# A change to a kernel

A Trainium2 kernel in raw Bass. Each change is traced through the code before it is run; then its result is given, and at the end why.

## The inputs

From the reference program:

~~~python
kernel_name = 'mk_decoder_preln_d2_seqx_r8_d6f03a'
~~~

The reference program's inputs, by name, type and shape:

~~~text
x: float32 [32, 56, 128]
ctx_1024: float32 [32, 1500, 128]
L0_attn_Wq: float32 [128, 128]
L0_attn_Wk: float32 [128, 128]
L0_attn_Wv: float32 [128, 128]
L0_attn_rel_table: float32 [255, 16]
L0_attn_gamma: float32 [128]
L0_attn_beta: float32 [128]
L0_xattn_Wq: float32 [128, 1024]
L0_xattn_bq: float32 [1024]
L0_xattn_Wk: float32 [128, 1024]
L0_xattn_bk: float32 [1024]
L0_xattn_Wv: float32 [128, 1024]
L0_xattn_bv: float32 [1024]
L0_xattn_Wo: float32 [1024, 128]
L0_xattn_bo: float32 [128]
L0_ffn_Wg: float32 [128, 8]
L0_ffn_W1: float32 [8, 128, 512]
L0_ffn_b1: float32 [8, 512]
L0_ffn_W2: float32 [8, 512, 128]
L0_ffn_b2: float32 [8, 128]
L1_attn_k1: float32 [16, 128]
L1_attn_k2: float32 [16, 128]
L1_attn_k3: float32 [16, 128]
L1_attn_a1: float32 [16, 64, 1]
L1_attn_a2: float32 [16, 64, 1]
L1_attn_b1: float32 [16, 64, 1]
L1_attn_b2: float32 [16, 64, 1]
L1_attn_c: float32 [16, 64, 1]
L1_attn_value_weight: float32 [16, 128, 64]
L1_attn_output_weight: float32 [16, 128, 64]
L1_xattn_Wq: float32 [128, 128]
L1_xattn_Wk: float32 [128, 128]
L1_xattn_Wv: float32 [128, 128]
L1_xattn_Wo: float32 [128, 128]
L1_ffn_shared_gate: float32 [256, 128]
L1_ffn_shared_up: float32 [256, 128]
L1_ffn_shared_down: float32 [128, 256]
L1_ffn_gate_w: float32 [8, 128, 256]
L1_ffn_up_w: float32 [8, 128, 256]
L1_ffn_down_w: float32 [8, 256, 128]
L1_ffn_router_w: float32 [8, 128]
L1_ffn_routing_bias: float32 [8]
~~~

## The kernel

This version passes the check below. Parts that the changes do not touch are left out, as marked.

~~~python
import numpy as np
import concourse.bass as bass
from contextlib import ExitStack
from concourse import mybir
ALU = mybir.AluOpType
ACT = mybir.ActivationFunctionType
F32 = mybir.dt.float32
BF16 = mybir.dt.bfloat16
F16 = mybir.dt.float16
AX = mybir.AxisListType.X
B, S, D, H = 32, 56, 128, 16
NT = 16
TP = NT * 128
# ... lines 14 to 20 left out
    def wait_ge(self, sem, n):
        if self.had.get(id(sem), 0) < n:
            self.had[id(sem)] = n
            self.e.wait_ge(sem, n)
class Signal:
    def __init__(self, sem, base, step):
        self.sem, self.base, self.step = sem, base, step
    def __call__(self, n):
        return self.sem, self.base + self.step * n
class Stage:
    def __init__(self, **parts):
        self.parts = parts
    def run(self, engine, e, w):
        if engine in self.parts:
            self.parts[engine](e, w)
def decoder(nc, a, out):
    with ExitStack() as ctx:
# ... lines 38 to 40 left out
        def signal(name, total, step=1):
            if name not in sems:
                sems[name] = [ctx.enter_context(nc.semaphore(name)), 0]
            s = Signal(sems[name][0], sems[name][1], step)
            sems[name][1] += total * step
            return s
        ps = ctx.enter_context(nc.psum_tensor("ps", [128, 8, 512], F32))
        XR = sb("XR", [128, NT, D])
        ident = sb("ident", [128, 128])
        XT = [sb("XT0", [128, TP]), sb("XT1", [128, TP])]
# ... lines 51 to 57 left out
        def mem(n, dt=F32):
            w = n if dt == F32 else (n + 1) // 2
            place["used"] += w
            assert place["used"] <= ARENA_WORDS, place["used"]
            o = place["used"] - w if place["low"] else ARENA_WORDS - place["used"]
            v = ARENA[:, o:o + w]
            return v if dt == F32 else v.bitcast(dt)
# ... lines 65 to 86 left out
        def ln_turn(e, w, k, t, bk, free):
            n = 16 * k + t
            w.wait_ge(*id_in(1))
            if free[bk]:
                w.wait_ge(*free[bk])
            w.wait_ge(*ln_x(n + 1))
            e.transpose(ps[:, bk, 0:128], xn[:, n % 4, :], ident[:, :]).then_inc(ln_t.sem, 1)
            free[bk] = ln_out(n + 1)
        def ln_copy(e, w, k, t, bk):
            n = 16 * k + t
            w.wait_ge(*ln_t(n + 1))
            e.copy(XT[k % 2][:, 128 * t:128 * t + 128], ps[:, bk, 0:128]).then_inc(ln_out.sem, 1)
        def final_dve(e, w, k, t):
            ln_stats(e, w, k, t)
            if t:
# ... lines 102 to 117 stand in the diff
            w.wait_ge(*xr_zero(1))
            for h in range(2):
                e.dma_start(XR[64 * h:64 * h + S, :, :], xv[h]).then_inc(x_in.sem, 16)
            e.dma_start(ident[:, :], a["c_ident"]).then_inc(id_in.sem, 16)
        def first_pool(e, w):
            e.memset(XR[:, :, :], 0.0).then_inc(xr_zero.sem, 1)
# ... lines 124 to 136 left out
        def l0_attn():
# ... lines 138 to 152 left out
            xT = XT[0]
# ... lines 154 to 175 left out
            def load(e, w):
# ... lines 177 to 187 left out
            def prep_pool(e, w):
                e.memset(bT[0:112, :, :], 0.0).then_inc(bias_zero.sem, 1)
            def pe(e, w):
                def scores(t):
# ... lines 192 to 196 left out
                    for r in range(2):
                        rows = slice(64 * r, 64 * r + 64)
# ... lines 199 to 399 left out
        def l0_xattn():
# ... lines 401 to 438 left out
            def prep_pool(e, w):
                e.memset(one1[0:1, :], 1.0).then_inc(one_set.sem, 1)
                e.memset(E, 0.0).then_inc(pad_zero.sem, 1)
# ... lines 442 to 446 left out
            def pe(e, w):
# ... lines 448 to 471 left out
                def scores(t):
# ... lines 473 to 478 left out
                    for c in range(8):
                        for b in range(2):
                            for r in range(2):
                                rows = slice(64 * r, 64 * r + 64)
# ... lines 483 to 486 left out
                def turn(t):
                    w.wait_ge(*divided(t + 1))
                    for g in range(2):
                        w.wait_ge(*free[T_BANK + g])
                        for k in range(4):
                            m = e.transpose(ps[:, T_BANK + g, 128 * k:128 * k + 128],
                                            E[:, t % 3, 4 * g + k].rearrange("p r k -> p (r k)"), ident[:, :])
                        m.then_inc(turned.sem, 1)
                        free[T_BANK + g] = p_cp(2 * t + g + 1)
# ... lines 496 to 628 left out
            def pool(e, w):
                w.wait_ge(*xb_cp(1))
                for t in range(NT):
                    e.tensor_tensor(XR[:, t, :], XR[:, t, :], xb, ALU.add).then_inc(added.sem, 1)
                for t in range(NT + 1):
                    if t < NT:
# ... lines 635 to 637 left out
                        e.tensor_tensor(Ei, Ei, rc[:, i].rearrange("p c r -> p (c r)").unsqueeze(2).broadcast_to([128, 16, 56]),
                                        ALU.mult).then_inc(divided.sem, 1)
                    if t >= 1:
# ... lines 641 to 809 stand in the diff
            def prep_pool(e, w):
                e.memset(oneb, 1.0).then_inc(ones_set.sem, 1)
            def prep_dve(e, w):
                w.wait_ge(*f0_in(len(loads)))
# ... lines 814 to 864 stand in the diff
                e.tensor_tensor(G, L, b8(t2), ALU.subtract).then_inc(gates.sem, 1)
                w.wait_ge(*gate_exp(1))
                e.tensor_reduce(t2, G, AX, ALU.add).then_inc(gates.sem, 1)
                w.wait_ge(*gates(3))
# ... lines 869 to 880 stand in the diff
                w.wait_ge(*kept(4))
                e.tensor_tensor(K1, K1, K2, ALU.add).then_inc(kept.sem, 1)
                e.tensor_tensor(t8, M1, M2, ALU.add).then_inc(weigh.sem, 1)
                w.wait_ge(*weigh(1))
                e.tensor_tensor(t8, t8, G, ALU.mult).then_inc(weigh.sem, 1)
                w.wait_ge(*weigh(2))
                e.tensor_reduce(t3, t8, AX, ALU.add).then_inc(weigh.sem, 1)
                w.wait_ge(*weigh(3))
                e.tensor_scalar(t3, t3, 1e-9, None, ALU.add).then_inc(weigh.sem, 1)
# ... lines 890 to 915 stand in the diff
            ow = mem(1024).rearrange("p (c n) -> p c n", c=8)
            k3 = mem(48)
            tri = mem(128)
# ... lines 919 to 921 left out
            A_, C_, ar, ai = (spare[:, i] for i in range(4))
# ... lines 923 to 928 left out
            xT = XT[1]
            p = "L1_attn_"
            loads = [(vw, a[p + "value_weight"]), (ow, a[p + "output_weight"]), (k3, a[p + "k123"]),
                     (tri, a["c_tri"]), (nv, a["c_n"])]
            row = lambda n: a[p + n].rearrange("(o n) -> o n", o=1).broadcast_to([128, 1024])
            a1_in, a2_in = signal("a1_in", len(loads), 16), signal("a2_in", 5, 16)
            angle, sine, total = signal("angle", 10), signal("sine", 2), signal("total", 4)
# ... lines 936 to 942 left out
            h16 = lambda v: v.rearrange("p (h k) -> p h k", h=16)
            wide = lambda v: v.unsqueeze(2).broadcast_to([128, 16, 64])
            def load(e, w):
# ... lines 946 to 956 stand in the diff
                if r > 1:
                    return
                if part == 0:
                    w.wait_ge(*a1_in(len(loads)))
                    w.wait_ge(*a2_in(3 + 2 * r))
                    e.scalar_tensor_tensor(ar, A_, nv, ar, ALU.mult, ALU.add).then_inc(angle.sem, 1)
                    w.wait_ge(*angle(5 * r + 1))
                    e.tensor_scalar(ai, ar, 1.0 / TWO_PI, 12582912.0, ALU.mult, ALU.add).then_inc(angle.sem, 1)
# ... lines 965 to 978 left out
            def chore_act(e, w, i):
# ... lines 980 to 984 left out
            def pe(e, w):
# ... lines 986 to 1008 left out
                def turn(t):
                    w.wait_ge(*o_add(t + 1))
                    for hf in range(2):
                        if free[5 + hf]:
                            w.wait_ge(*free[5 + hf])
                        for c in range(4):
                            k = 4 * hf + c
                            m = e.transpose(ps[:, 5 + hf, 128 * c:128 * c + 128], O[:, t % 2, 128 * k:128 * k + 128], ident[:, :])
                        m.then_inc(turned.sem, 1)
                        free[5 + hf] = o_cp(2 * t + hf + 1)
# ... lines 1019 to 1114 left out
            def pool(e, w):
                between = stages[4].parts["between"]
                for t in range(NT + 3):
                    stages[4].parts["early_pool"](e, w, t, ("total",))
                    u = t - 1
                    if 0 <= u < NT:
# ... lines 1121 to 1124 left out
                        e.tensor_tensor(h16(O2), h16(Vs[:, u % 3]), wide(z[:, u % 3, 16:32]), ALU.mult).then_inc(o2_mul.sem, 1)
                        w.wait_ge(*o_mul(u + 1))
                        w.wait_ge(*o2_mul(u + 1))
                        e.tensor_tensor(O[:, u % 2], O[:, u % 2], O2, ALU.add).then_inc(o_add.sem, 1)
# ... lines 1129 to 1131 left out
                        between.append(ln_inv(64 + t - 3 + 1))
                    if t < 4:
                        stages[4].parts["chore_pool"](e, w, t)
# ... lines 1135 to 1141 stand in the diff
            hm = mem(2)
            cos, sin = mem(SK), mem(SK)
            cq, sq = mem(64), mem(64)
# ... lines 1145 to 1168 left out
            Y = mem(128)
            YT = mem(2 * 128).rearrange("p (i n) -> p i n", i=2)
            xT = XT[0]
            p = "L1_xattn_"
            loads = [(wq, a[p + "WqT"]), (wqr, a[p + "WqRT"]), (wk, a[p + "WkT"]), (wv, a[p + "WvT"]), (wo, a[p + "WoT"]),
# ... lines 1174 to 1248 left out
            def order():
# ... lines 1250 to 1334 left out
            def sp_step(e, w, step):
                kind, b = step[:2]
                if kind == "query" and b in (0, 3):
# ... lines 1338 to 1344 left out
                    D = QD[:, :, sl]
# ... lines 1346 to 1353 left out
                elif kind == "stack":
# ... lines 1355 to 1357 left out
                    D = KD[b % 2]
# ... lines 1359 to 1367 left out
            def sp(e, w):
                for r in (48, 112):
                    dst, src = ones(KSb, r)
                    e.dma_start(dst, src).then_inc(c2_in.sem, 16)
                pace = None
                for step in order():
                    if step[0] == "score":
                        pace = scored(2 * (NK * step[1] + step[2]) + 2)
                    elif step[0] in ("write", "stack", "fetch") and pace:
                        w.wait_ge(*pace)
                    sp_step(e, w, step)
# ... lines 1379 to 1566 left out
            def dve(e, w):
                w.wait_ge(*c1_in(len(loads)))
                for step in order():
                    dve_step(e, w, step)
# ... lines 1571 to 1573 left out
            def act_step(e, w, step):
# ... lines 1575 to 1597 left out
                elif kind == "score":
# ... lines 1599 to 1602 left out
                    for h in range(2):
                        w.wait_ge(*scored(2 * n + h + 1))
                        e.activation(Pb[0:KT, n % NP_, 448 * h:448 * h + 448], ps[0:KT, b1[h], 0:448], ACT.Exp,
                                     bias=0.0, scale=1.0).then_inc(exped.sem, 1)
# ... lines 1607 to 1684 left out
            return Stage(load=load, chore_pool=chore_pool, between=between, early_sp=early_sp, early_pe=early_pe, early_dve=early_dve,
                         early_act=early_act, early_pool=early_pool, sp=sp, pe=pe, dve=dve, act=act, pool=pool,
                         end=lambda: [ln_t(96), ln_x(96), ln_out(96), ln_inv(96), joined(NT)])
        def l1_ffn():
            wr, rb = mem(8), mem(8)
            wg = mem(9 * 256).rearrange("p (e f) -> p e f", e=9)
# ... lines 1691 to 1700 stand in the diff
                     (rb, a[p + "routing_bias"].rearrange("(o n) -> o n", o=1).broadcast_to([128, 8])),
                     (wg[:, 0:8], a[p + "gate_w"].rearrange("e d f -> d e f")),
                     (wu[:, 0:8], a[p + "up_w"].rearrange("e d f -> d e f")),
                     (wg[:, 8], a[p + "shared_gateT"]), (wu[:, 8], a[p + "shared_upT"]),
# ... lines 1705 to 1762 stand in the diff
                    for mark in stages[k - 1].parts["end"]():
                        w.wait_ge(*mark)
                if k == 5:
                    s.run("load" if engine == "sp" else "prep_" + engine, e, w)
                elif k + 1 < 5 and engine != "dve":
                    stages[k + 1].run("load" if engine == "sp" else "prep_" + engine, e, w)
                s.run(engine, e, w)
        def on_sync(e):
            w = Waits(e)
            first_sp(e, w)
            stages[0].run("load", e, w)
# ... lines 1774 to 1783 stand in the diff
            program("pe", e, w)
        def on_vector(e):
            w = Waits(e)
# ... lines 1787 to 1833 left out
def kernel(**inputs):
# ... lines 1835 to 1842 left out
    for n in ("Wq", "Wk", "Wv", "rel_table", "gamma", "beta"):
        d["L0_attn_" + n] = g["L0_attn_" + n]
    for n in ("Wq", "Wk", "Wv", "Wo", "bo"):
# ... lines 1846 to 1853 stand in the diff
    d["L1_attn_k123"] = _np.concatenate([g["L1_attn_k1"], g["L1_attn_k2"], g["L1_attn_k3"]], 0).T
    for n in ("a1", "a2", "b1", "b2", "c"):
        d["L1_attn_" + n] = g["L1_attn_" + n].reshape(1024)
    row = _np.arange(128)
    row = 16 * (row % 8) + 8 * (row // 32 % 2) + 4 * (row // 64) + row // 8 % 4
    for n in ("Wv", "Wo"):
        d["L1_xattn_" + n + "T"] = g["L1_xattn_" + n].T
    for n in ("Wq", "Wk"):
        d["L1_xattn_" + n + "T"] = g["L1_xattn_" + n][row].T
# ... lines 1863 to 1879 left out
~~~

## The check

Each version is built for the chip and then run in the instruction-level simulator with its race detector on. The run must end, and the outputs must be finite and agree with the reference within bounds. A version can fail by a data race, a semaphore race, a deadlock, NaN or inf, wrong values, a read of memory that it has not written, or a refusal by the build. The simulator fills memory that was never written with NaN and refuses most reads of bytes that still belong to an earlier tile.

## Change 1, to the kernel above

~~~diff
--- before.py
+++ after.py
@@ -102,16 +102,16 @@
                 ln_scale(e, w, k, t - 1)
             if t == NT - 1:
                 ln_scale(e, w, k, t)
-        def final_pe(e, w, k, t, free):
+        def final_pe(e, w, k, t, free, banks=(7, 7)):
             if t:
-                ln_turn(e, w, k, t - 1, 7, free)
+                ln_turn(e, w, k, t - 1, banks[(t - 1) % 2], free)
             if t == NT - 1:
-                ln_turn(e, w, k, t, 7, free)
-        def final_act(e, w, k, t):
+                ln_turn(e, w, k, t, banks[t % 2], free)
+        def final_act(e, w, k, t, banks=(7, 7)):
             if t:
-                ln_copy(e, w, k, t - 1, 7)
+                ln_copy(e, w, k, t - 1, banks[(t - 1) % 2])
             if t == NT - 1:
-                ln_copy(e, w, k, t, 7)
+                ln_copy(e, w, k, t, banks[t % 2])
         free = [None] * 8
         def first_sp(e, w):
             xv = a["x"].rearrange("(t h) s d -> h s t d", h=2)
@@ -641,169 +641,277 @@
                         ln_power(e, w, 2, t - 1)
             return Stage(load=load, prep_pool=prep_pool, prep_dve=prep_dve, pe=pe, dve=dve, act=act, pool=pool,
                          end=lambda: [ln_t(48), ln_x(48), ln_out(48), ln_inv(48)])
-        def top2(e, w, L, M, t1, t8, L2, rev, best, key):
+        def one_hot(e, w, cur, M, t1, t8, rev, best, c):
             b8 = lambda v: v.unsqueeze(2).broadcast_to([128, NT, 8])
-            r8 = rev.unsqueeze(1).broadcast_to([128, NT, 8])
-            cur, c = L, key
-            for k in range(2):
-                e.tensor_reduce(t1, cur, AX, ALU.max).then_inc(best.sem, 1)
-                w.wait_ge(*best(c + 1))
-                e.tensor_tensor(t8, cur, b8(t1), ALU.is_equal).then_inc(best.sem, 1)
-                w.wait_ge(*best(c + 2))
-                e.tensor_tensor(t8, t8, r8, ALU.mult).then_inc(best.sem, 1)
-                w.wait_ge(*best(c + 3))
-                e.tensor_reduce(t1, t8, AX, ALU.max).then_inc(best.sem, 1)
-                w.wait_ge(*best(c + 4))
-                e.tensor_tensor(M[k], t8, b8(t1), ALU.is_equal).then_inc(best.sem, 1)
-                w.wait_ge(*best(c + 5))
-                c += 5
-                if k == 0:
-                    e.tensor_scalar(t8, M[0], -3e38, None, ALU.mult).then_inc(best.sem, 1)
-                    w.wait_ge(*best(c + 1))
-                    e.tensor_tensor(L2, t8, L, ALU.add).then_inc(best.sem, 1)
-                    w.wait_ge(*best(c + 2))
-                    cur, c = L2, c + 2
+            e.tensor_reduce(t1, cur, AX, ALU.max).then_inc(best.sem, 1)
+            w.wait_ge(*best(c + 1))
+            e.tensor_tensor(t8, cur, b8(t1), ALU.is_equal).then_inc(best.sem, 1)
+            w.wait_ge(*best(c + 2))
+            e.tensor_tensor(t8, t8, rev.unsqueeze(1).broadcast_to([128, NT, 8]), ALU.mult).then_inc(best.sem, 1)
+            w.wait_ge(*best(c + 3))
+            e.tensor_reduce(t1, t8, AX, ALU.max).then_inc(best.sem, 1)
+            w.wait_ge(*best(c + 4))
+            e.tensor_tensor(M, t8, b8(t1), ALU.is_equal).then_inc(best.sem, 1)
+            w.wait_ge(*best(c + 5))
+        def top1(e, w, L, M, t1, t8, L2, rev, best):
+            one_hot(e, w, L, M, t1, t8, rev, best, 0)
+            e.tensor_scalar(t8, M, -3e38, None, ALU.mult).then_inc(best.sem, 1)
+            w.wait_ge(*best(6))
+            e.tensor_tensor(L2, t8, L, ALU.add).then_inc(best.sem, 1)
+            w.wait_ge(*best(7))
         def small8(n):
             return [mem(NT * 8).rearrange("p (t e) -> p t e", t=NT) for _ in range(n)]
-        def experts(xT, ne, nchunk, up, down, hT, W, bias, gate, sg, weighted, chore, hidden_zero):
-            jobs = [(x, n) for n in range(4) for x in range(ne)]
+        WD = nc.dram_tensor("token_weights", [2, 8, TP], F32, kind="Internal").ap()
+        NY = 8
+        def experts(xT, order, nchunk, up, down, bias, gate, W, final, due, mid_pe, mid_dve, chores):
+            ne = len(order)
+            K = 4 * ne
+            lead = ne - 8
             per = nchunk * (2 if gate else 1)
-            up_mm, gated = signal("up_mm", len(jobs) * per), signal("gated", len(jobs) * nchunk)
-            hidden, down_mm = signal("hidden", len(jobs) * nchunk if gate else 0), signal("down_mm", len(jobs))
-            summed = signal("ffn_sum", len(jobs) * 4)
+            hT = mem(2 * nchunk * 448).rearrange("p (i c n) -> p i c n", i=2, c=nchunk)
+            Y = mem(NY * 448).rearrange("p (i n) -> p i n", i=NY)
+            acc = mem(2 * 512).rearrange("p (i n) -> p i n", i=2)
+            wT = mem(128)
+            sg = mem(2 * 448).rearrange("p (i n) -> p i n", i=2) if gate else None
+            WB = mem(8 * 512).rearrange("p (x n) -> p x n", x=8)
+            wd = WD[1 if gate else 0]
+            up_mm, gated = signal("up_mm", K * per), signal("gated", K * nchunk)
+            hidden, down_mm = signal("hidden", K * nchunk if gate else 0), signal("down_mm", K)
+            y_cp, scaled, summed = signal("y_cp", K), signal("scaled", K), signal("ffn_sum", K - 4)
+            acc_zero, acc_turn, acc_add = signal("acc_zero", 1), signal("acc_turn", 4), signal("acc_add", 4)
+            weighed, w_turn, w_cp, wd_out = signal("weighed", 1), signal("w_turn", 1), signal("w_cp", 1), signal("wd_out", 1, 16)
+            wb_in = [signal("wb_in%d" % g, 4, 16) for g in range(4)]
+            real = lambda v: v.rearrange("p (b s) -> p b s", b=8)[:, :, 0:56]
+            dense = lambda v: v.rearrange("p (b s) -> p b s", b=8)
+            def used(j):
+                n, i = divmod(j, ne)
+                return summed(n * (ne - 1) + i) if i else scaled(j + 1)
+            def turn_weights(e, w):
+                w.wait_ge(*weighed(1))
+                w.wait_ge(*free[6])
+                e.transpose(ps[:, 6, 0:128], W, ident[:, :]).then_inc(w_turn.sem, 1)
+                free[6] = w_cp(1)
+            def copy_weights(e, w):
+                w.wait_ge(*w_turn(1))
+                e.tensor_copy(wT, ps[:, 6, 0:128]).then_inc(w_cp.sem, 1)
+            def sp(e, w):
+                w.wait_ge(*w_cp(1))
+                e.dma_start(wd.rearrange("x (t p) -> (x t) p", t=NT), wT).then_inc(wd_out.sem, 16)
+                w.wait_ge(*wd_out(1))
+                for n in range(4):
+                    for g in range(4):
+                        if n:
+                            w.wait_ge(*scaled((n - 1) * ne + lead + 2 * g + 2))
+                        e.dma_start(WB[:, 2 * g:2 * g + 2, :], wd[2 * g:2 * g + 2, 512 * n:512 * n + 512]
+                                    .unsqueeze(0).broadcast_to([128, 2, 512])).then_inc(wb_in[g].sem, 16)
+                    if n == 1 and final:
+                        stages[3].parts["load_rest"](e, w)
+                    if n and not final:
+                        store(e, w, n - 1)
+                if not final:
+                    store(e, w, 3)
+            def store(e, w, n):
+                ov = out.rearrange("(t h) s d -> h s t d", h=2)
+                w.wait_ge(*acc_add(n + 1))
+                for h in range(2):
+                    e.dma_start(ov[h][:, 4 * n:4 * n + 4, :], XR[64 * h:64 * h + S, 4 * n:4 * n + 4, :]).then_inc(stored.sem, 16)
             def pe(e, w):
-                def second(k):
-                    x, n = jobs[k]
-                    bk = 6 + k % 2
-                    w.wait_ge(*(hidden if gate else gated)(nchunk * (k + 1)))
-                    if free[bk]:
-                        w.wait_ge(*free[bk])
-                    for t in range(4):
-                        for c in range(nchunk):
-                            m = e.matmul(ps[:, bk, 128 * t:128 * t + 128], hT[:, k % 2, c, 128 * t:128 * t + 128], down(x, c),
-                                         start=(c == 0), stop=(c == nchunk - 1))
-                    m.then_inc(down_mm.sem, 1)
-                    free[bk] = summed(4 * k + 4)
-                    if chore and x == ne - 1:
-                        for t in range(4):
-                            final_pe(e, w, 3, 4 * n + t, free)
+                def turn(n):
+                    w.wait_ge(*free[6])
+                    w.wait_ge(*summed((n + 1) * (ne - 1)))
+                    for i in range(4):
+                        m = e.transpose(ps[:, 6, 128 * i:128 * i + 128], acc[:, n % 2, 128 * i:128 * i + 128], ident[:, :])
+                    m.then_inc(acc_turn.sem, 1)
+                    free[6] = acc_add(n + 1)
                 nb = 0
-                for k in range(len(jobs) + 1):
-                    if k < len(jobs):
-                        x, n = jobs[k]
-                        rhs = xT[:, 512 * n:512 * n + 512].rearrange("p (b s) -> p b s", b=8)[:, :, 0:56]
+                for k in range(K + 1):
+                    if k < K:
+                        n, i = divmod(k, ne)
+                        x = order[i]
+                        rhs = real(xT[:, 512 * n:512 * n + 512])
                         for c in range(nchunk):
                             for wt in ([gate, up] if gate else [up]):
-                                bk = nb % 6
+                                bk = nb % 4
                                 nb += 1
                                 if free[bk]:
                                     w.wait_ge(*free[bk])
                                 e.matmul(ps[:, bk, 0:448], wt(x, c), rhs, start=True, stop=True).then_inc(up_mm.sem, 1)
                                 free[bk] = (hidden if gate and wt is up else gated)(nchunk * k + c + 1)
+                    mid_pe(e, w, k)
                     if k >= 1:
-                        second(k - 1)
+                        j = k - 1
+                        n, i = divmod(j, ne)
+                        x = order[i]
+                        bk = 4 + j % 2
+                        w.wait_ge(*(hidden if gate else gated)(nchunk * (j + 1)))
+                        if free[bk]:
+                            w.wait_ge(*free[bk])
+                        for c in range(nchunk):
+                            m = e.matmul(ps[:, bk, 0:448], down(x, c), hT[:, j % 2, c, :], start=(c == 0), stop=(c == nchunk - 1))
+                        m.then_inc(down_mm.sem, 1)
+                        free[bk] = y_cp(j + 1)
+                        if n and i == 2:
+                            turn(n - 1)
+                        if n and final and i in (5, 6):
+                            for t in range(2):
+                                final_pe(e, w, 3, 4 * (n - 1) + 2 * (i - 5) + t, free, (7, 7))
+                turn(3)
+                if final:
+                    for t in range(4):
+                        final_pe(e, w, 3, 12 + t, free, (0, 1))
             def act(e, w):
-                w.wait_ge(*hidden_zero(1))
                 nb = 0
-                for k in range(len(jobs)):
-                    x, n = jobs[k]
-                    for c in range(nchunk):
-                        ov = ps[:, nb % 6, 0:448].rearrange("p (b s) -> p b s", b=8)
+                for k in range(K + 1):
+                    if k < K:
+                        x = order[k % ne]
+                        for c in range(nchunk):
+                            if gate:
+                                if nchunk * k + c >= 2:
+                                    w.wait_ge(*hidden(nchunk * k + c - 1))
+                                w.wait_ge(*up_mm(nb + 1))
+                                e.activation(sg[:, c % 2, :], ps[:, nb % 4, 0:448], ACT.Silu, bias=0.0, scale=1.0) \
+                                    .then_inc(gated.sem, 1)
+                                nb += 2
+                            else:
+                                if k >= 2:
+                                    w.wait_ge(*down_mm(k - 1))
+                                w.wait_ge(*up_mm(nb + 1))
+                                e.activation(hT[:, k % 2, c, :], ps[:, nb % 4, 0:448], ACT.Gelu, bias=bias(x, c), scale=1.0) \
+                                    .then_inc(gated.sem, 1)
+                                nb += 1
+                    if k >= 1:
+                        j = k - 1
+                        n, i = divmod(j, ne)
+                        if j >= NY:
+                            w.wait_ge(*used(j - NY))
+                        w.wait_ge(*down_mm(j + 1))
                         if gate:
-                            g = sg[:, c % 2, :].rearrange("p (b s) -> p b s", b=8)
-                            if nchunk * k + c >= 2:
-                                w.wait_ge(*hidden(nchunk * k + c - 1))
-                            w.wait_ge(*up_mm(nb + 1))
-                            e.activation(g, ov, ACT.Silu, bias=0.0, scale=1.0).then_inc(gated.sem, 1)
-                            nb += 2
+                            e.copy(Y[:, j % NY, :], ps[:, 4 + j % 2, 0:448]).then_inc(y_cp.sem, 1)
                         else:
-                            hv = hT[:, k % 2, c, :].rearrange("p (b s) -> p b s", b=8)[:, :, 0:56]
-                            if k >= 2:
-                                w.wait_ge(*down_mm(k - 1))
-                            w.wait_ge(*up_mm(nb + 1))
-                            e.activation(hv, ov, ACT.Gelu, bias=bias(x, c), scale=1.0).then_inc(gated.sem, 1)
-                            nb += 1
-                    if chore and k >= 1 and jobs[k - 1][0] == ne - 1:
+                            e.activation(Y[:, j % NY, :], ps[:, 4 + j % 2, 0:448], ACT.Identity, bias=bias(order[i], None),
+                                         scale=1.0).then_inc(y_cp.sem, 1)
+                        if n and final and i in (5, 6):
+                            for t in range(2):
+                                final_act(e, w, 3, 4 * (n - 1) + 2 * (i - 5) + t, (7, 7))
+                    if k in chores["act"]:
+                        stages[3].parts["chore_act"](e, w, chores["act"][k])
+                if final:
+                    for t in range(4):
+                        final_act(e, w, 3, 12 + t, (0, 1))
+            def dve(e, w):
+                def weigh(j):
+                    n, i = divmod(j, ne)
+                    x = order[i]
+                    y = dense(Y[:, j % NY, :])
+                    o = y if i else real(acc[:, n % 2, :])
+                    if i == 0:
+                        w.wait_ge(*acc_zero(1))
+                        if n >= 2:
+                            w.wait_ge(*acc_turn(n - 1))
+                    w.wait_ge(*y_cp(j + 1))
+                    if x < 8:
+                        w.wait_ge(*wb_in[x // 2](n + 1))
+                        e.tensor_tensor(o, y, real(WB[:, x, :]), ALU.mult).then_inc(scaled.sem, 1)
+                    else:
+                        e.tensor_copy(o, y).then_inc(scaled.sem, 1)
+                def add(j):
+                    n, i = divmod(j, ne)
+                    if i:
+                        o = real(acc[:, n % 2, :])
+                        w.wait_ge(*scaled(j + 1))
+                        if i > 1:
+                            w.wait_ge(*summed(n * (ne - 1) + i - 1))
+                        e.tensor_tensor(o, o, dense(Y[:, j % NY, :]), ALU.add).then_inc(summed.sem, 1)
+                    if n and i == 2:
+                        rows(n - 1)
+                def rows(n):
+                    r = XR[:, 4 * n:4 * n + 4, :]
+                    w.wait_ge(*acc_turn(n + 1))
+                    e.tensor_tensor(r, ps[:, 6, :].rearrange("p (t n) -> p t n", t=4), r, ALU.add).then_inc(acc_add.sem, 1)
+                    if final:
+                        w.wait_ge(*acc_add(n + 1))
                         for t in range(4):
-                            final_act(e, w, 3, 4 * jobs[k - 1][1] + t)
-                    if k >= 2 and chore:
-                        chore("act", e, w, k - 2)
-                if chore:
-                    for t in range(4):
-                        final_act(e, w, 3, 12 + t)
-            def dve(e, w):
-                for k in range(len(jobs) + 1):
-                    if k < len(jobs) and gate:
+                            final_dve(e, w, 3, 4 * n + t)
+                done = 0
+                for k in range(K + 1):
+                    if k < K and gate:
                         if k >= 2:
                             w.wait_ge(*down_mm(k - 1))
-                        w.wait_ge(*hidden_zero(1))
                         for c in range(nchunk):
                             i = nchunk * k + c
-                            hv = hT[:, k % 2, c, :].rearrange("p (b s) -> p b s", b=8)[:, :, 0:56]
-                            o2 = ps[:, (2 * i + 1) % 6, 0:448].rearrange("p (b s) -> p b s", b=8)
-                            g = sg[:, c % 2, :].rearrange("p (b s) -> p b s", b=8)
                             w.wait_ge(*gated(i + 1))
                             w.wait_ge(*up_mm(2 * i + 2))
-                            e.tensor_tensor(hv, o2, g, ALU.mult).then_inc(hidden.sem, 1)
-                    if k == 0:
-                        continue
-                    x, n = jobs[k - 1]
-                    bk = 6 + (k - 1) % 2
-                    w.wait_ge(*down_mm(k))
-                    for t in range(4):
-                        tile = 4 * n + t
-                        o = ps[:, bk, 128 * t:128 * t + 128]
-                        if x > 0:
-                            w.wait_ge(*summed(4 * (k - 2) + t + 1))
-                        if weighted(x):
-                            e.scalar_tensor_tensor(XR[:, tile, :], o, W[:, tile, x:x + 1], XR[:, tile, :],
-                                                   ALU.mult, ALU.add).then_inc(summed.sem, 1)
-                        else:
-                            e.tensor_tensor(XR[:, tile, :], o, XR[:, tile, :], ALU.add).then_inc(summed.sem, 1)
-                    if chore and x == ne - 1:
-                        for t in range(4):
-                            w.wait_ge(*summed(4 * (k - 1) + t + 1))
-                            final_dve(e, w, 3, 4 * n + t)
-                    if k >= 2 and chore:
-                        chore("dve", e, w, k - 2)
+                            e.tensor_tensor(hT[:, k % 2, c, :], ps[:, (2 * i + 1) % 4, 0:448], sg[:, c % 2, :], ALU.mult) \
+                                .then_inc(hidden.sem, 1)
+                    mid_dve(e, w, k)
+                    while done < min(due(k), K):
+                        weigh(done)
+                        if done:
+                            add(done - 1)
+                        done += 1
+                    if k in chores["dve"]:
+                        stages[3].parts["chore_dve"](e, w, chores["dve"][k])
+                add(K - 1)
+                rows(3)
             def pool(e, w):
-                if chore:
+                e.memset(acc, 0.0).then_inc(acc_zero.sem, 1)
+                if final:
                     for t in range(NT):
                         ln_power(e, w, 3, t)
-            return pe, dve, act, pool, [summed(4 * len(jobs)), down_mm(len(jobs)), gated(len(jobs) * nchunk)]
+            return pe, dve, act, pool, sp, turn_weights, copy_weights, weighed, [acc_add(4), scaled(K), y_cp(K)]
         def l0_ffn():
             wg = mem(8)
             w1 = mem(8 * 512).rearrange("p (e f) -> p e f", e=8)
             w2 = mem(8 * 512).rearrange("p (e c n) -> p e c n", e=8, c=4)
             b1 = mem(32).rearrange("p (e c) -> p e c", e=8)
-            b2 = mem(128)
+            b2 = mem(8)
             rev = mem(8)
             val = mem(1)
             tri = mem(128)
             trib, oneb = mem(128, BF16), mem(128, BF16)
             Mb = [mem(128, BF16).rearrange("p (t e) -> p t e", t=NT) for _ in range(2)]
-            L, G, L2, t8, M1, M2, K1, K2, W = small8(9)
+            L, G, L2, t8, M1, M2, K1, K2 = small8(8)
+            W = mem(128)
             t1, t2, t3 = mem(NT), mem(NT), mem(NT)
-            wT = mem(TP)
-            hT = mem(2 * 4 * 512).rearrange("p (i c n) -> p i c n", i=2, c=4)
             xT = XT[0]
             p = "L0_ffn_"
             loads = [(wg, a[p + "Wg"]), (w1, a[p + "W1"].rearrange("e d f -> d e f")),
                      (w2, a[p + "W2"].rearrange("e (c f) d -> f e c d", c=4)),
-                     (b1, a[p + "b1"].rearrange("e f c -> f e c")), (b2[0:8, :], a[p + "b2"]),
+                     (b1, a[p + "b1"].rearrange("e f c -> f e c")), (b2, a[p + "b2"]),
                      (rev, a["c_rev"]), (val, a["c_valid"]), (tri, a["c_tristrict"])]
             f0_in = signal("f0_in", len(loads), 16)
             ones_set, tri_cast = signal("ones_set", 1), signal("tri_cast", 1)
-            hidden_zero = signal("hidden_zero", 1)
             routed, logits = signal("routed", 1), signal("logits", 1)
             gates, gate_exp, best, picked = signal("gates", 5), signal("gate_exp", 1), signal("best", 12), signal("picked", 2)
             counted, kept = signal("counted", 2), signal("kept", 5)
-            weigh, weighed = signal("weigh", 6), signal("weighed", 1)
-            w_turn, w_cp, b2_mm, b2_add = (signal(n, 4) for n in ("w_turn", "w_cp", "b2_mm", "b2_add"))
-            x_pe, x_dve, x_act, x_pool, _ = experts(
-                xT, 8, 4, lambda x, c: w1[:, x, 128 * c:128 * c + 128], lambda x, c: w2[:, x, c, :], hT, W,
-                lambda x, c: b1[:, x, c:c + 1], None, None, lambda x: True,
-                lambda engine, e, w, i: stages[3].parts["chore_" + engine](e, w, i), hidden_zero)
+            weigh = signal("weigh", 6)
+            def count(e, w):
+                w.wait_ge(*ones_set(1))
+                w.wait_ge(*tri_cast(1))
+                w.wait_ge(*picked(2))
+                for k in range(2):
+                    bk = 6 + k
+                    cnt = ps[:, bk, 0:128].rearrange("p (t e) -> p t e", t=NT)
+                    w.wait_ge(*free[bk])
+                    e.matmul(cnt, trib, Mb[k], start=True, stop=False, skip_group_check=True)
+                    for t in range(NT - 1):
+                        m = e.matmul(cnt[:, t + 1:NT, :], oneb, Mb[k][:, t:t + 1, :].broadcast_to([128, NT - 1 - t, 8]),
+                                     start=False, stop=(k == 0 and t == NT - 2), skip_group_check=True)
+                    if k == 1:
+                        for t in range(NT):
+                            m = e.matmul(cnt, oneb, Mb[0][:, t:t + 1, :].broadcast_to([128, NT, 8]), start=False,
+                                         stop=(t == NT - 1), skip_group_check=True)
+                    m.then_inc(counted.sem, 1)
+                    free[bk] = kept((1, 3)[k])
+            def mid_pe(e, w, k):
+                if k == 1:
+                    count(e, w)
+                if k == 2:
+                    turn_weights(e, w)
+            x_pe, x_dve, x_act, x_pool, x_sp, turn_weights, copy_weights, weighed, _ = experts(
+                xT, range(8), 4, lambda x, c: w1[:, x, 128 * c:128 * c + 128], lambda x, c: w2[:, x, c, :],
+                lambda x, c: b2[:, x:x + 1] if c is None else b1[:, x, c:c + 1], None, W, True, lambda k: k, mid_pe,
+                lambda e, w, k: None, {"dve": {8: 0, 10: 1, 12: 2, 18: 3, 20: 4, 22: 5}, "act": {11: 1, 21: 4}})
             def load(e, w):
                 for dst, src in loads:
                     e.dma_start(dst, src).then_inc(f0_in.sem, 16)
@@ -814,51 +922,17 @@
                 e.tensor_copy(trib, tri).then_inc(tri_cast.sem, 1)
             def pe(e, w):
                 w.wait_ge(*f0_in(len(loads)))
-                w.wait_ge(*free[0])
+                w.wait_ge(*free[6])
                 for t in range(NT):
                     w.wait_ge(*ln_out(32 + t + 1))
-                    m = e.matmul(ps[:, 0, 8 * t:8 * t + 8], xT[:, 128 * t:128 * t + 128], wg, start=True, stop=True)
+                    m = e.matmul(ps[:, 6, 8 * t:8 * t + 8], xT[:, 128 * t:128 * t + 128], wg, start=True, stop=True)
                 m.then_inc(routed.sem, 1)
-                free[0] = logits(1)
-                w.wait_ge(*ones_set(1))
-                w.wait_ge(*tri_cast(1))
-                w.wait_ge(*picked(2))
-                for k in range(2):
-                    cnt = ps[:, 1 + k, 0:128].rearrange("p (t e) -> p t e", t=NT)
-                    if free[1 + k]:
-                        w.wait_ge(*free[1 + k])
-                    e.matmul(cnt, trib, Mb[k], start=True, stop=False, skip_group_check=True)
-                    for t in range(NT - 1):
-                        m = e.matmul(cnt[:, t + 1:NT, :], oneb, Mb[k][:, t:t + 1, :].broadcast_to([128, NT - 1 - t, 8]),
-                                     start=False, stop=(k == 0 and t == NT - 2), skip_group_check=True)
-                    if k == 1:
-                        for t in range(NT):
-                            m = e.matmul(cnt, oneb, Mb[0][:, t:t + 1, :].broadcast_to([128, NT, 8]), start=False,
-                                         stop=(t == NT - 1), skip_group_check=True)
-                    m.then_inc(counted.sem, 1)
-                    free[1 + k] = kept((1, 3)[k])
-                w.wait_ge(*weighed(1))
-                for n in range(4):
-                    bk = 3 + n % 2
-                    w.wait_ge(*free[bk])
-                    for i in range(4):
-                        m = e.transpose(ps[0:8, bk, 128 * i:128 * i + 128], W[:, 4 * n + i, :], ident[:, :])
-                    m.then_inc(w_turn.sem, 1)
-                    free[bk] = w_cp(n + 1)
-                    bk = 5 + n % 2
-                    w.wait_ge(*w_cp(n + 1))
-                    w.wait_ge(*free[bk])
-                    for i in range(4):
-                        t = 4 * n + i
-                        m = e.matmul(ps[:, bk, 128 * i:128 * i + 128], wT[0:8, 128 * t:128 * t + 128], b2[0:8, :],
-                                     start=True, stop=True)
-                    m.then_inc(b2_mm.sem, 1)
-                    free[bk] = b2_add(n + 1)
+                free[6] = logits(1)
                 x_pe(e, w)
             def dve(e, w):
                 b8 = lambda v: v.unsqueeze(2).broadcast_to([128, NT, 8])
                 w.wait_ge(*routed(1))
-                e.tensor_copy(L, ps[:, 0, 0:128].rearrange("p (t e) -> p t e", t=NT)).then_inc(logits.sem, 1)
+                e.tensor_copy(L, ps[:, 6, 0:128].rearrange("p (t e) -> p t e", t=NT)).then_inc(logits.sem, 1)
                 w.wait_ge(*logits(1))
                 e.tensor_reduce(t2, L, AX, ALU.max).then_inc(gates.sem, 1)
                 w.wait_ge(*gates(1))
@@ -869,12 +943,13 @@
                 e.reciprocal(t2, t2).then_inc(gates.sem, 1)
                 w.wait_ge(*gates(4))
                 e.tensor_tensor(G, G, b8(t2), ALU.mult).then_inc(gates.sem, 1)
-                top2(e, w, L, (M1, M2), t1, t8, L2, rev, best, 0)
+                top1(e, w, L, M1, t1, t8, L2, rev, best)
+                one_hot(e, w, L2, M2, t1, t8, rev, best, 7)
                 for k in range(2):
                     e.tensor_scalar(Mb[k], (M1, M2)[k], val, None, ALU.mult).then_inc(picked.sem, 1)
                 for k in range(2):
                     w.wait_ge(*counted(k + 1))
-                    e.tensor_scalar((K1, K2)[k], ps[:, 1 + k, 0:128].rearrange("p (t e) -> p t e", t=NT), 895.5, None,
+                    e.tensor_scalar((K1, K2)[k], ps[:, 6 + k, 0:128].rearrange("p (t e) -> p t e", t=NT), 895.5, None,
                                     ALU.is_lt).then_inc(kept.sem, 1)
                     w.wait_ge(*kept(2 * k + 1))
                     e.tensor_tensor((K1, K2)[k], (K1, K2)[k], (M1, M2)[k], ALU.mult).then_inc(kept.sem, 1)
@@ -890,26 +965,18 @@
                 w.wait_ge(*weigh(4))
                 e.reciprocal(t3, t3).then_inc(weigh.sem, 1)
                 w.wait_ge(*weigh(5))
-                e.tensor_tensor(W, G, b8(t3), ALU.mult).then_inc(weigh.sem, 1)
+                e.tensor_tensor(G, G, b8(t3), ALU.mult).then_inc(weigh.sem, 1)
                 w.wait_ge(*weigh(6))
-                e.tensor_tensor(W, W, K1, ALU.mult).then_inc(weighed.sem, 1)
-                for n in range(4):
-                    w.wait_ge(*b2_mm(n + 1))
-                    e.tensor_tensor(XR[:, 4 * n:4 * n + 4, :], ps[:, 5 + n % 2, :].rearrange("p (t n) -> p t n", t=4),
-                                    XR[:, 4 * n:4 * n + 4, :], ALU.add).then_inc(b2_add.sem, 1)
-                w.wait_ge(*b2_add(4))
+                e.tensor_tensor(W.rearrange("p (e t) -> p t e", e=8), G, K1, ALU.mult).then_inc(weighed.sem, 1)
+                copy_weights(e, w)
                 x_dve(e, w)
             def act(e, w):
                 w.wait_ge(*gates(2))
                 e.activation(G, G, ACT.Exp, bias=0.0, scale=1.0).then_inc(gate_exp.sem, 1)
-                for n in range(4):
-                    w.wait_ge(*w_turn(n + 1))
-                    e.copy(wT[0:8, 512 * n:512 * n + 512], ps[0:8, 3 + n % 2, :]).then_inc(w_cp.sem, 1)
                 x_act(e, w)
             def pool(e, w):
-                e.memset(hT, 0.0).then_inc(hidden_zero.sem, 1)
                 x_pool(e, w)
-            return Stage(load=load, prep_pool=prep_pool, prep_dve=prep_dve, pe=pe, dve=dve, act=act, pool=pool,
+            return Stage(load=load, prep_pool=prep_pool, prep_dve=prep_dve, pe=pe, dve=dve, act=act, pool=pool, sp=x_sp,
                          end=lambda: [ln_t(64), ln_x(64), ln_out(64), ln_inv(64)])
         def l1_attn():
             vw = mem(1024)
@@ -946,11 +1013,12 @@
                 for dst, src in loads:
                     e.dma_start(dst, src).then_inc(a1_in.sem, 16)
                 e.dma_start(C_, row("c")).then_inc(a2_in.sem, 16)
-                for r, (an, bn) in enumerate((("a1", "b1"), ("a2", "b2"))):
-                    if r:
-                        w.wait_ge(*total(2))
-                    e.dma_start(A_, row(an)).then_inc(a2_in.sem, 16)
-                    e.dma_start(ar, row(bn)).then_inc(a2_in.sem, 16)
+                e.dma_start(A_, row("a1")).then_inc(a2_in.sem, 16)
+                e.dma_start(ar, row("b1")).then_inc(a2_in.sem, 16)
+            def load_rest(e, w):
+                w.wait_ge(*total(2))
+                e.dma_start(A_, row("a2")).then_inc(a2_in.sem, 16)
+                e.dma_start(ar, row("b2")).then_inc(a2_in.sem, 16)
             def chore_dve(e, w, i):
                 r, part = divmod(i, 3)
                 Pk = (P1, P2)[r] if r < 2 else None
@@ -1135,7 +1203,7 @@
                     stages[4].parts["early_pool"](e, w, t, ("sine", "low"))
             def sp(e, w):
                 stages[4].parts["early_sp"](e, w)
-            return Stage(load=load, chore_dve=chore_dve, chore_act=chore_act, sp=sp, pe=pe, dve=dve, act=act, pool=pool,
+            return Stage(load=load, load_rest=load_rest, chore_dve=chore_dve, chore_act=chore_act, sp=sp, pe=pe, dve=dve, act=act, pool=pool,
                          end=lambda: [ln_t(80), ln_x(80), ln_out(80), ln_inv(80)])
         def l1_xattn():
             wq, wqr, wk, wv, wo = (mem(128) for _ in range(5))
@@ -1691,10 +1759,9 @@
             wu = mem(9 * 256).rearrange("p (e f) -> p e f", e=9)
             wd = mem(9 * 256).rearrange("p (e c n) -> p e c n", e=9, c=2)
             rev = mem(8)
-            L, L2, t8, M1, M2, W = small8(6)
+            L, L2, t8, M1, M2 = small8(5)
+            W = mem(128)
             t1 = mem(NT)
-            sg = mem(2 * 448).rearrange("p (i n) -> p i n", i=2)
-            hT = mem(2 * 2 * 512).rearrange("p (i c n) -> p i c n", i=2, c=2)
             xT = XT[1]
             p = "L1_ffn_"
             loads = [(wr, a[p + "router_wT"]),
@@ -1705,58 +1772,66 @@
                      (wd[:, 0:8], a[p + "down_w"].rearrange("e (c f) d -> f e c d", c=2)),
                      (wd[:, 8], a[p + "shared_downT"].rearrange("(c f) d -> f c d", c=2)),
                      (rev, a["c_rev"])]
-            f1_in, hidden_zero = signal("f1_in", len(loads), 16), signal("hidden_zero", 1)
+            f1_in = signal("f1_in", len(loads), 16)
             routed, logits, logit_exp = signal("routed", 1), signal("logits", 3), signal("logit_exp", 1)
-            best, weigh, weighed = signal("best", 12), signal("weigh", 4), signal("weighed", 1)
-            x_pe, x_dve, x_act, _, x_end = experts(
-                xT, 9, 2, lambda x, c: wu[:, x, 128 * c:128 * c + 128], lambda x, c: wd[:, x, c, :], hT, W,
-                None, lambda x, c: wg[:, x, 128 * c:128 * c + 128], sg, lambda x: x < 8, None, hidden_zero)
+            best, weigh = signal("best", 12), signal("weigh", 4)
+            def mid_pe(e, w, k):
+                if k == 3:
+                    turn_weights(e, w)
+            def mid_dve(e, w, k):
+                if k == 0:
+                    one_hot(e, w, L2, M2, t1, t8, rev, best, 7)
+                if k == 1:
+                    e.tensor_tensor(t8, M1, M2, ALU.add).then_inc(weigh.sem, 1)
+                    w.wait_ge(*weigh(1))
+                    e.tensor_tensor(L, L, t8, ALU.mult).then_inc(weigh.sem, 1)
+                    w.wait_ge(*weigh(2))
+                    e.tensor_reduce(t1, L, AX, ALU.add).then_inc(weigh.sem, 1)
+                    w.wait_ge(*weigh(3))
+                    e.reciprocal(t1, t1).then_inc(weigh.sem, 1)
+                    w.wait_ge(*weigh(4))
+                    e.tensor_tensor(W.rearrange("p (e t) -> p t e", e=8), L, t1.unsqueeze(2).broadcast_to([128, NT, 8]),
+                                    ALU.mult).then_inc(weighed.sem, 1)
+                if k == 3:
+                    copy_weights(e, w)
+            x_pe, x_dve, x_act, x_pool, x_sp, turn_weights, copy_weights, weighed, x_end = experts(
+                xT, (8, 0, 1, 2, 3, 4, 5, 6, 7), 2, lambda x, c: wu[:, x, 128 * c:128 * c + 128], lambda x, c: wd[:, x, c, :],
+                None, lambda x, c: wg[:, x, 128 * c:128 * c + 128], W, False, lambda k: 0 if k < 6 else min(k, 2 * k - 10),
+                mid_pe, mid_dve, {"dve": (), "act": ()})
             def load(e, w):
                 for dst, src in loads:
                     e.dma_start(dst, src).then_inc(f1_in.sem, 16)
             def pe(e, w):
                 w.wait_ge(*f1_in(len(loads)))
-                w.wait_ge(*free[0])
+                w.wait_ge(*free[6])
                 for t in range(NT):
                     w.wait_ge(*ln_out(80 + t + 1))
-                    m = e.matmul(ps[:, 0, 8 * t:8 * t + 8], xT[:, 128 * t:128 * t + 128], wr, start=True, stop=True)
+                    m = e.matmul(ps[:, 6, 8 * t:8 * t + 8], xT[:, 128 * t:128 * t + 128], wr, start=True, stop=True)
                 m.then_inc(routed.sem, 1)
-                free[0] = logits(1)
+                free[6] = logits(1)
                 x_pe(e, w)
             def dve(e, w):
                 w.wait_ge(*f1_in(len(loads)))
                 w.wait_ge(*routed(1))
-                e.tensor_tensor(L, ps[:, 0, 0:128].rearrange("p (t e) -> p t e", t=NT),
+                e.tensor_tensor(L, ps[:, 6, 0:128].rearrange("p (t e) -> p t e", t=NT),
                                 rb.unsqueeze(1).broadcast_to([128, NT, 8]), ALU.add).then_inc(logits.sem, 1)
                 w.wait_ge(*logit_exp(1))
                 e.tensor_scalar(L, L, 1.0, None, ALU.add).then_inc(logits.sem, 1)
                 w.wait_ge(*logits(2))
                 e.reciprocal(L, L).then_inc(logits.sem, 1)
                 w.wait_ge(*logits(3))
-                top2(e, w, L, (M1, M2), t1, t8, L2, rev, best, 0)
-                e.tensor_tensor(t8, M1, M2, ALU.add).then_inc(weigh.sem, 1)
-                w.wait_ge(*weigh(1))
-                e.tensor_tensor(W, L, t8, ALU.mult).then_inc(weigh.sem, 1)
-                w.wait_ge(*weigh(2))
-                e.tensor_reduce(t1, W, AX, ALU.add).then_inc(weigh.sem, 1)
-                w.wait_ge(*weigh(3))
-                e.reciprocal(t1, t1).then_inc(weigh.sem, 1)
-                w.wait_ge(*weigh(4))
-                e.tensor_tensor(W, W, t1.unsqueeze(2).broadcast_to([128, NT, 8]), ALU.mult).then_inc(weighed.sem, 1)
-                w.wait_ge(*weighed(1))
+                top1(e, w, L, M1, t1, t8, L2, rev, best)
                 x_dve(e, w)
             def act(e, w):
                 w.wait_ge(*logits(1))
                 e.activation(L, L, ACT.Exp, bias=0.0, scale=-1.0).then_inc(logit_exp.sem, 1)
                 x_act(e, w)
-            def prep_pool(e, w):
-                e.memset(hT, 0.0).then_inc(hidden_zero.sem, 1)
-            return Stage(load=load, prep_pool=prep_pool, pe=pe, dve=dve, act=act, end=lambda: x_end)
+            return Stage(load=load, pe=pe, dve=dve, act=act, pool=x_pool, sp=x_sp, end=lambda: x_end)
+        stored = signal("stored", 8, 16)
         stages = []
         for k, f in enumerate((l0_attn, l0_xattn, l0_ffn, l1_attn, l1_xattn, l1_ffn)):
             place.update(used=0, low=k % 2 == 0)
             stages.append(f())
-        stored = signal("stored", 2, 16)
         def program(engine, e, w):
             for k, s in enumerate(stages):
                 if k:
@@ -1774,10 +1849,7 @@
             program("sp", e, w)
             for mark in stages[5].parts["end"]():
                 w.wait_ge(*mark)
-            ov = out.rearrange("(t h) s d -> h s t d", h=2)
-            for h in range(2):
-                e.dma_start(ov[h], XR[64 * h:64 * h + S, :, :]).then_inc(stored.sem, 16)
-            w.wait_ge(*stored(2))
+            w.wait_ge(*stored(8))
         def on_tensor(e):
             w = Waits(e)
             first_pe(e, w)
@@ -1846,8 +1918,9 @@
         d["L0_xattn_" + n] = g["L0_xattn_" + n]
     for n in ("bq", "bk", "bv"):
         d["L0_xattn_" + n] = g["L0_xattn_" + n].reshape(8, 128).T
-    for n in ("Wg", "W1", "W2", "b2"):
+    for n in ("Wg", "W1", "W2"):
         d["L0_ffn_" + n] = g["L0_ffn_" + n]
+    d["L0_ffn_b2"] = g["L0_ffn_b2"].T
     d["L0_ffn_b1"] = g["L0_ffn_b1"].reshape(8, 4, 128).transpose(0, 2, 1)
     d["L1_attn_value_weight"] = g["L1_attn_value_weight"].transpose(1, 0, 2).reshape(128, 1024)
     d["L1_attn_output_weight"] = g["L1_attn_output_weight"].transpose(0, 2, 1).reshape(8, 128, 128).transpose(1, 0, 2)
~~~

### Trace

1. The diff in order.
   - `final_pe`/`final_act` take a bank pair.
   - `top2` is split into `one_hot` and `top1`, both on `best`.
   - `experts` is rewritten. Up products use banks 0-3, down products 4-5, turns 6, LN 7. New buffers are `Y`, `acc`, `wT`, `WB` and DRAM `WD`. New semaphores are `y_cp`, `scaled`, `acc_zero`, `acc_turn`, `acc_add`, `wd_out` and `wb_in0..3`.
   - `l0_ffn` routes in bank 6, counts in 6 and 7, turns `W` at k=2, and uses `b2` as a bias.
   - `l1_attn` splits off `load_rest`.
   - `l1_ffn` routes in bank 6, with the second top and the weights in `mid_dve`.
   - `stored` grows to 8. Input `L0_ffn_b2` is transposed.

2. LN banks. Is any turn copied from another bank? Turns 0..10 use (7, 7) on both engines. Turns 11..15 use (0, 1): turn 11 goes to bank 1 in PE and in ACT, and 15 to bank 1. `ln_turn` waits `free[bk]`, which at the first turn in each of banks 0 and 1 holds the last `gated` and then `ln_out`, or `ln_out` of bank 7. Closed.

3. `best` counts. `one_hot` at c=0 reaches 5, `top1` adds 6 and 7, and `one_hot` at c=7 reaches 12. The signal total is 12. `L2` is read only after `best(7)`.

4. Weights layout. `W.rearrange("p (e t) -> p t e")` stores column 16e+t. The transpose gives row 16e+t and column p. `"x (t p) -> (x t) p"` puts that at wd[e, 128t+p], the column numbering of `xT`. `WB` takes columns 512n to 512n+511, and `real` picks 8 groups of 56. Every `W` column is written, since 8·16=128. The transpose waits `weighed(1)`, the copy `w_turn(1)`, the DMA `w_cp(1)`, and the reads `wd_out(1)`. The Trainium skill's DMA page says two DMAs are not ordered by their queue and that the full completion count orders them; `wd_out(1)` is that count.

5. `WB` refill. L0, n=1, g=0 waits `scaled(2)`, meaning experts 0 and 1 used; g=3 waits `scaled(8)`. L1 has ne=9 and lead=1: n=1, g=0 waits `scaled(3)`, meaning experts 8, 0, 1. At n=3, g=3 it waits 18+1+8=27, the last job of n=2. Each `wb_in[g]` has one DMA in flight, as DVE's use of the earlier fill follows its wait. Closed.

6. Down product. Out is `down(x, c).T @ hT`, [d, 448], in bank 4 or 5. `down` is [f, d] and `hT` is [f, tokens], so the result is y transposed. With bias b2 added before the weight, w·(y+b2) equals the old two terms. `b2` is [128, 8] after `.T`, and column x is a [128, 1] bias. ACT reads it after `down_mm`, which follows PE's `f0_in` wait.

7. `acc` pads. `acc_zero` is set by Pool and waited by DVE before the first write, and PE waits `summed`, which follows. Pads stay zero through all four n. For n=2 the first write waits `acc_turn(1)`, the turn of n=0; n=3 waits `acc_turn(2)`. Chunk outputs then fill bank 6 fully, 4·128 columns, and `rows` reads them after `acc_turn(n + 1)`.

8. `Y` slots, eight of them. Job 8 waits `used(0)`, which is `scaled(1)`; job 9 waits `summed(1)`, the add of job 1. For L1 job 17 (slot 1), `used(9)` is `scaled(10)`, since i=0. `add(j)` waits `scaled(j + 1)`, and from i=2 the previous `summed`. The total per n is ne-1, so 28 and 32 in all, K-4 in both.

9. `hT` and up banks. Gelu at k waits `down_mm(k - 1)`, which frees job k-2. In L1, gate banks are 0 and 2 and up banks 1 and 3; DVE reads (2i+1)%4, matching `nb`. `free` is `gated` for the gate and `hidden` for up. `sg` at c waits the `hidden` two back.

10. Counting banks. Routing ends with `free[6] = logits(1)`. `count` takes bank 6 after it and bank 7 after its previous release. `kept(1)` and `kept(3)` follow the two PSUM reads. `turn_weights` waits `kept(1)`. The unguarded `*free[6]` needs a non-None entry: the old text also unpacked bank 6 unguarded before any stage-2 use, and stage 3 sets it for later. Bank 7 is set by the default `final_pe`.

11. Does `count` at k=1 stall the routing? DVE needs `counted` before `x_dve`. PE needs only ACT for k=0 and k=1, and ACT's first step needs `gates(2)`. So PE reaches `count`, DVE finishes the weights, and PE at k=2 turns them. No cycle.

12. L1 early trips. DVE does hidden(0), second top, hidden(1), `weighed`, hidden(2), hidden(3), copy. PE at k=3 needs hidden of job 2 for its banks, then `weighed`; both precede DVE's copy at k=3. `due` gives 2, 4, 6, 8, 10 at k=6..10. ACT at k=9 needs `used(0)`, issued at DVE k=6. PE's turn at k=12 (job 11) needs `summed(8)`, issued at DVE k=10. `rows(0)` comes at DVE k=13. The last are `add(35)`, then `rows(3)` after `turn(3)`.

13. L0 LN chain. `rows(0)` at DVE k=12 waits the turn at PE k=11, which waits `summed(7)` from k=9. Scales 0..2 precede PE turns 0..2 at k=14, 15. `rows(2)` makes scales 7..10, and PE turns 7..10 follow at n=3. Scales 11..15 interleave with turns 11..15; only four `xn` slots exist, and scale 15 needs turn 11, whose input is already scaled. No cycle.

14. SP order with `load_rest`. It waits `total(2)` after the n=1 fills. DVE issues those chores at k=8, 10, 12, needing only n=1 fills, and ACT's at k=11. The n=2 fills are needed at weigh(16), k=17, and chore 3 at k=18 waits `a2_in(5)`. The body of `chore_act` is left out; `sine` has two increments, matching indices 1 and 4. Prior A_ and ar use is covered by `total(2)`.

15. Stores. `store(n)` waits `acc_add(n + 1)` and reads tiles 4n..4n+3, which no one writes again. n=0 is stored after the n=1 fills, so `rows(0)` can proceed. Eight increments match `stored(8)`.

16. Removed waits. `hidden_zero` goes with the padded `hT`: every 448-wide slot is now written in full. `b2_add` goes with its matmuls. Stage 2 ends on `ln_*(64)`, after the last PE, DVE and ACT work; SP's fills are all consumed by then.

17. Space. L0_ffn now adds up to about 22249 words (89 KB) against roughly 16100 before. Low and high stages share the arena, and stage 3's early area and `ARENA_WORDS` are left out, so an overlap cannot be formed or shown.

18. Weighing. No printed line leads to a failure. The riskiest new access is the `WB` read of DRAM weights, closed by `wd_out(1)` and `wb_in[x // 2](n + 1)`. What remains is the unseen arena limit and semaphore names in left-out stages. A pass is the forecast.

Verdict before the run: it passes the check (chance of passing: 79 in 100).

### Result

The version passed the check. It also gave the right result on a Trainium2 chip.

## Why change 1 passed

A near version failed with a data race:

~~~text
PsumBankConflict: PSUM bank conflict (core 0): DVE READ(ps) and the earlier PE WRITE(ps) both use PSUM bank 6, partitions 0-31, and nothing orders them: the earlier instruction is PE instruction #2549 and engine DVE is only synchronized with PE instructions through #2546.
Prior Instruction I-4217 :  PE Matmult out=[dt.float32@ps_set+3456:[[4096, 128], [1, 128]]] in=[dt.float32@ident_set:[[128, 128], [1, 128]], dt.float32@ARENA_set+17897:[[44900, 128], [1, 128]]] start_tensor_calc=True stop_tensor_calc=True is_transpose=True tile_size=(128, 128) tile_position=(0, 0)  update:S[acc_turn]++1
[cut]
~~~

From that version to this one (the hunks that bear on the fault; 3 others are left out):

~~~diff
--- before.py
+++ after.py
@@ -679,5 +679,5 @@
             hidden, down_mm = signal("hidden", K * nchunk if gate else 0), signal("down_mm", K)
             y_cp, scaled, summed = signal("y_cp", K), signal("scaled", K), signal("ffn_sum", K - 4)
-            acc_zero, acc_turn, acc_add = signal("acc_zero", 1), signal("acc_turn", 16), signal("acc_add", 16)
+            acc_zero, acc_turn, acc_add = signal("acc_zero", 1), signal("acc_turn", 4), signal("acc_add", 4)
             weighed, w_turn, w_cp, wd_out = signal("weighed", 1), signal("w_turn", 1), signal("w_cp", 1), signal("wd_out", 1, 16)
             wb_in = [signal("wb_in%d" % g, 4, 16) for g in range(4)]
@@ -721,7 +721,7 @@
                     w.wait_ge(*summed((n + 1) * (ne - 1)))
                     for i in range(4):
-                        e.transpose(ps[:, 6, 128 * i:128 * i + 128], acc[:, n % 2, 128 * i:128 * i + 128], ident[:, :]) \
-                            .then_inc(acc_turn.sem, 1)
-                    free[6] = acc_add(4 * n + 4)
+                        m = e.transpose(ps[:, 6, 128 * i:128 * i + 128], acc[:, n % 2, 128 * i:128 * i + 128], ident[:, :])
+                    m.then_inc(acc_turn.sem, 1)
+                    free[6] = acc_add(n + 1)
                 nb = 0
                 for k in range(K + 1):
@@ -826,11 +826,11 @@
                         rows(n - 1)
                 def rows(n):
-                    for t in range(4 * n, 4 * n + 4):
-                        w.wait_ge(*acc_turn(t + 1))
-                        e.tensor_tensor(XR[:, t, :], ps[:, 6, 128 * (t % 4):128 * (t % 4) + 128], XR[:, t, :], ALU.add) \
-                            .then_inc(acc_add.sem, 1)
-                        if final:
-                            w.wait_ge(*acc_add(t + 1))
-                            final_dve(e, w, 3, t)
+                    r = XR[:, 4 * n:4 * n + 4, :]
+                    w.wait_ge(*acc_turn(n + 1))
+                    e.tensor_tensor(r, ps[:, 6, :].rearrange("p (t n) -> p t n", t=4), r, ALU.add).then_inc(acc_add.sem, 1)
+                    if final:
+                        w.wait_ge(*acc_add(n + 1))
+                        for t in range(4):
+                            final_dve(e, w, 3, 4 * n + t)
                 done = 0
                 for k in range(K + 1):
~~~

The most fragile place is PSUM bank 6, where `turn(n)` puts four transposes that DVE reads in `rows(n)`. In this version only the last transpose increments: `m.then_inc(acc_turn.sem, 1)`. `rows` waits `acc_turn(n + 1)` before its single read of the whole bank, so no PE write to the bank is still open. The next PE use waits `free[6] = acc_add(n + 1)`.

The near version incremented on each transpose, and `rows` read the first 128 columns after `acc_turn(t + 1)`. The message's write starts at 3456 = 6·512 + 384, the fourth transpose (#2549), while DVE is synchronized only through #2546, three earlier. The columns are disjoint, but the message's rule and the Trainium skill's PSUM page go by bank and quadrant.

The input offset 17897 = 17001 + 512 + 384 is slot 1 of `acc` in `l0_ffn`. The pair is likely `rows(3)`: for chunks 0 to 2 DVE first waits a `y_cp` that follows a later `down_mm`, after all four transposes. `turn(3)` has no later down product. On a chip the near version was not run; the skill page describes such a collision as an error with wrong data.

The trace in hindsight. The forecast was right. Step 7 decided it: it pairs full use of bank 6 with `rows` reading after `acc_turn(n + 1)`. It did not say that the single increment on the last transpose is what avoids a bank conflict, and step 18 named the `WB` read as riskiest instead. One detail of step 2 is loose: the first LN turn in bank 7 finds `kept(3)` in `free[7]`, set by `count`, and `ln_out` only from the next turn on; bank 7 is still closed. Steps 14 and 17 rested on left-out lines: the code that raises `total(2)`, the body of `chore_act`, and the arena limit. The pass settles for this run the open doubts on space, on semaphore names and on the `load_rest` order. The 22249 words of step 17 recount correctly.

To carry over. When several PE writes fill one PSUM bank that another engine reads, check that the reader waits for the last write to that bank, not just for the columns it reads; look hardest at the final chunk, where no later wait adds the order.
